# A change to a kernel

A Trainium2 kernel in raw Bass. Each change is traced through the code before it is run; then its result is given, and at the end why.

## The inputs

From the reference program:

~~~python
kernel_name = 'mk_adaln_d4_jaxref_r8_fcd7f0'
~~~

The reference program's inputs, by name, type and shape:

~~~text
L0_attn_hidden_states: float32 [2, 1024, 128]
L0_attn_W_in: float32 [512, 128]
L0_attn_conv_w: float32 [256, 1, 4]
L0_attn_conv_b: float32 [256]
L0_attn_W_x: float32 [40, 256]
L0_attn_W_dt: float32 [256, 8]
L0_attn_b_dt: float32 [256]
L0_attn_W_out: float32 [128, 256]
L0_attn_A_log: float32 [256, 16]
L0_attn_D: float32 [256]
L0_ffn_w_gate: float32 [352, 128]
L0_ffn_w_up: float32 [352, 128]
L0_ffn_w_down: float32 [128, 352]
L0_c: float32 [2, 128]
L0_wmod: float32 [128, 768]
L1_attn_W_q: float32 [128, 128]
L1_attn_b_q: float32 [128]
L1_attn_W_k: float32 [128, 128]
L1_attn_b_k: float32 [128]
L1_attn_W_v: float32 [128, 128]
L1_attn_b_v: float32 [128]
L1_attn_W_o: float32 [128, 128]
L1_attn_b_o: float32 [128]
L1_ffn_weight: float32 [128, 128]
L1_ffn_aux_weight1: float32 [128, 128]
L1_ffn_aux_weight2: float32 [128, 128]
L1_ffn_bias: float32 [128]
L1_c: float32 [2, 128]
L1_wmod: float32 [128, 768]
L2_attn_w_qkv: float32 [128, 384]
L2_attn_w_out: float32 [128, 128]
L2_ffn_gate_w: float32 [8, 128]
L2_ffn_wi_gate: float32 [8, 512, 128]
L2_ffn_wi_up: float32 [8, 512, 128]
L2_ffn_wo: float32 [8, 128, 512]
L2_c: float32 [2, 128]
L2_wmod: float32 [128, 768]
L3_attn_Wq: float32 [128, 128]
L3_attn_Wk: float32 [128, 128]
L3_attn_Wv: float32 [128, 128]
L3_attn_Wo: float32 [128, 128]
L3_attn_lambda_q1: float32 [8]
L3_attn_lambda_k1: float32 [8]
L3_attn_lambda_q2: float32 [8]
L3_attn_lambda_k2: float32 [8]
L3_attn_ln_w: float32 [16]
L3_attn_ln_b: float32 [16]
L3_ffn_gate_w: float32 [128, 8]
L3_ffn_w1: float32 [8, 128, 512]
L3_ffn_w2: float32 [8, 512, 128]
L3_c: float32 [2, 128]
L3_wmod: float32 [128, 768]
~~~

## The kernel

This version passes the check below. Parts that the changes do not touch are left out, as marked.

~~~python
from contextlib import ExitStack
import numpy as np
import concourse.bass as bass
from concourse import mybir
ALU = mybir.AluOpType
ACT = mybir.ActivationFunctionType
F32 = mybir.dt.float32
BF16 = mybir.dt.bfloat16
U32 = mybir.dt.uint32
I32 = mybir.dt.int32
AX_X = mybir.AxisListType.X
P = 128
D = 128
B, S = 2, 1024
NTOK = B * S
NT = NTOK // P
TPB = S // P
CH = 512
NCH = NTOK // CH
TPC = CH // P
CPB = S // CH
NL = 4
LN_EPS = 1e-5
DI, DS, DTR, KC = 256, 16, 8, 4
ET = DI // P
FI, FB = 352, 16
# ... lines 27 to 30 left out
NH, DH = 16, 8
# ... lines 32 to 35 left out
LAMBDA_INIT = 0.8 - 0.6 * float(np.exp(-0.3 * 12))
L3_SCORE = float(D3) ** -0.25
L3_EPS = 1e-8
# ... lines 39 to 46 stand in the diff
class Tally:
    def __init__(self, sem):
        self.sem, self.n = sem, 0
    def up(self):
        self.n += 1
        return self.sem, 1
    def now(self):
        return self.sem, self.n
# ... lines 55 to 57 left out
def _program(nc, A, out, top):
    def sem(name):
        return top.enter_context(nc.semaphore(name))
    def sb(name, shape, dt=F32, ctx=top):
        return ctx.enter_context(nc.sbuf_tensor("sb_" + name, shape, dt))
    pe, dv, ac, gp, sp = nc.tensor, nc.vector, nc.scalar, nc.gpsimd, nc.sync
    ps = top.enter_context(nc.psum_tensor("ps", [P, 8, CH], F32))
    x = sb("x", [P, NT, D])
    hT = sb("hT", [P, NTOK])
    xn = sb("xn", [P, NT, D])
    ident = sb("ident", [P, P])
# ... lines 69 to 71 left out
    silc = sb("silc", [P, NL, B])
    stats = sb("stats", [P, NT, 6])
    meanvar = sb("meanvar", [P, NT, 2])
# ... lines 75 to 81 stand in the diff
    l1_rows3 = sb("l1_rows3", [96, 4 * D], BF16)
    l1_sel3 = sb("l1_sel3", [96, P], BF16)
    f0_ctx = ExitStack()
# ... lines 85 to 92 left out
    ld = {}
    def load(grp, pairs):
        if grp not in ld:
            ld[grp] = (sem("ld_" + grp), 16 * len(pairs))
        for dst, src in pairs:
            sp.dma_start(dst, src).then_inc(ld[grp][0], 16)
    def load_weights(grp, names):
        load(grp, [(w[n][:], A[n]) for n in names])
    v_step, a_step, g_step = Tally(sem("v_step")), Tally(sem("a_step")), Tally(sem("g_step"))
# ... lines 102 to 115 left out
    def x_ready(e, stage):
        e.wait_ge(ln_stat, NCH * (stage + 1))
    def deviations(stage, c):
        ts = slice(c * TPC, (c + 1) * TPC)
        gp.wait_ge(ln_stat, NCH * stage + c + 1)
        gp.tensor_scalar(rstd[:, ts], meanvar[:, ts, 1], LN_EPS, None, ALU.add).then_inc(*g_step.up())
        gp.wait_ge(*g_step.now())
        gp.tensor_tensor(rstd[:, ts], rstd[:, ts], half[:, ts], ALU.pow).then_inc(ln_rstd, 1)
    def normalise(stage, c):
        dv.wait_ge(ln_rstd, NCH * stage + c + 1)
# ... lines 126 to 129 left out
    def close_chunk(stage, c):
        dv.wait_ge(x_new, NCH * stage + c + 1)
# ... lines 132 to 136 left out
    def normalised(e, stage, c):
        e.wait_ge(ln_xn, NCH * stage + c + 1)
# ... lines 139 to 155 left out
    def fp4(src, dst, rows, nb, tmp, small):
# ... lines 157 to 159 left out
        blk = lambda a: a.rearrange("p (k i) -> p k i", i=FB)
        wide = lambda a: a.unsqueeze(2).to_broadcast([rows, nb, FB])
        dv.tensor_reduce(sc, blk(src), AX_X, ALU.max, apply_absolute_value=True).then_inc(*v_step.up())
# ... lines 163 to 173 left out
        dv.tensor_tensor(blk(v), blk(src), wide(rs), ALU.mult).then_inc(*v_step.up())
        yield
        dv.wait_ge(*v_step.now())
        dv.tensor_scalar(e.bitcast(U32), v.bitcast(U32), 0x7F800000, None, ALU.bitwise_and).then_inc(*v_step.up())
# ... lines 178 to 187 left out
        dv.tensor_tensor(v, v, e, ALU.subtract).then_inc(*v_step.up())
# ... lines 189 to 201 left out
    def sync_start():
        load("x", [(x[:], A["x"])])
        load("ident", [(ident[:], A["ident"])])
        for grp in ("mod", "f0", "l0"):
            load_weights(grp, [n for n in w if n.split("_")[1] == grp])
        load_weights("rest", [n for grp in ("l1", "l2", "f2", "l3") for n in w if n.split("_")[1] == grp])
        sp.dma_start(A["moe_y"].rearrange("(b p) r -> p b r", p=P),
                     A["c_f2_zero"].unsqueeze(1).to_broadcast([P, 2 * NT, D])).then_inc(moe_filled, 16)
    def scalar_start():
        ac.wait_ge(*ld["mod"])
        ac.activation(silc[:], w["c_mod_c"][:], ACT.Silu).then_inc(*a_step.up())
        ac.wait_ge(mod_mm, MOD_F)
        ac.activation(modF[:].rearrange("p l j b -> p (l j b)"), ps[:, 4, 0:NL * 4 * B], ACT.Copy).then_inc(mod_act, 1)
# ... lines 215 to 218 left out
        ac.activation(mod0[:, 0].rearrange("p b d -> p (b d)"), ps[:, 5, 0:B * D], ACT.Copy).then_inc(mod_act, 1)
# ... lines 220 to 223 left out
        ac.activation(twice, g_ps, ACT.Abs, scale=2.0).then_inc(mod_act, 1)
# ... lines 225 to 251 left out
    def tensor_gates():
        pe.wait_ge(mod_act, ACT_MOD0)
        rows = [(l, b, part) for l in range(NL) for part in (2, 5) for b in range(B)]
# ... lines 255 to 282 left out
    def layer0_mixer(ctx):
# ... lines 284 to 412 left out
        def tensor_scan():
# ... lines 414 to 423 left out
            def c_row(k, i):
                b, n = divmod(k, DS)
                row, hf = (DS + n, i) if i < CPB else (n, CPB - 1)
# ... lines 427 to 741 left out
    def gpsimd_layer1_constants():
        rows, wo = w["w_l1_rows"], w["w_l1_o"]
# ... lines 744 to 752 left out
        for r0 in (0, 32, 64):
            gp.memset(l1_sel3[r0:r0 + 1, :], 1.0)
        for r0, rest in ((32, 1), (64, 2)):
# ... lines 756 to 765 left out
    def layer0_ffn(ctx):
        G = TPC
        EARLY = (B - 1) * CPB
        NG = NT // G
        tmp = sb("f0_tmp", [P, 2, G * FI], ctx=ctx)
# ... lines 771 to 779 left out
        x_tr, xq, gu, silu, hid = sem("f0_xtr"), sem("f0_xq"), sem("f0_gu"), sem("f0_silu"), sem("f0_hid")
# ... lines 781 to 851 left out
        def tensor():
# ... lines 853 to 896 left out
            def keep_busy(at):
                pe.wait_ge(*at)
                for _ in range(3):
                    pe.matmul(ps[:, 0, 0:FI], ident[:], wguT[:, 0, :], start=True, stop=True)
# ... lines 901 to 963 left out
    def layer1_mixer(ctx):
        wq, wkv, wf, bq = w["w_l1_q"], w["w_l1_kv"], w["w_l1_ffn"], w["w_l1_bq"]
        decc, decr, blk = w["c_l1_decc"], w["c_l1_decr"], w["c_l1_blk"]
# ... lines 967 to 1199 left out
    def load_late(stage, groups):
        x_ready(sp, stage)
        for grp, names in groups:
            for name in names:
                w[name] = sb("s" + name, list(A[name].shape), A[name].dtype, ctx=last_ctx)
            load_weights(grp, names)
# ... lines 1206 to 1238 left out
    def layer2_mixer(ctx):
# ... lines 1240 to 1242 left out
        R = 9 * DH
        HG = 4
# ... lines 1245 to 1278 left out
        turns = [([(k - 1 - i, i) for i in (2, 1, 0) if 0 <= k - 1 - i < len(units)], k if k < len(units) else None)
# ... lines 1280 to 1282 left out
        for splits, _ in turns:
# ... lines 1284 to 1294 left out
        def order():
# ... lines 1296 to 1330 left out
            at_max, at_out, s_max, s_out = 0.0, 0.0, 0, 0
            gen_max, gen_out = maxima(0), None
            while s_out < NSET:
                if s_max < NSET and at_max < (at_out if gen_out else s_out) + LEAD:
                    step, at = next(gen_max)
# ... lines 1336 to 1344 left out
                step, at = next(gen_out)
# ... lines 1346 to 1358 left out
        for step in steps:
# ... lines 1360 to 1371 left out
        def tensor():
# ... lines 1373 to 1391 left out
            def maxima(n, s, group):
# ... lines 1393 to 1413 left out
                elif group[0] == "all":
                    _, t, _, key = group
                    for h in range(HG):
                        m = score(h // 2, h % 2 * 256, 256, h, t, key, True, True)
                else:
                    _, t, _, key, width, pair = group
# ... lines 1420 to 1423 left out
            for step in steps:
# ... lines 1425 to 1433 left out
                elif kind == "score":
                    _, _, qc, kt, h, q0, width = step
# ... lines 1436 to 1442 left out
                elif kind == "pv":
                    _, _, qc, kt, width = step
# ... lines 1445 to 1486 left out
        def scalar():
# ... lines 1488 to 1502 left out
            for step in steps:
                kind = step[0]
                if kind == "score":
                    _, s, qc, kt, h, q0, width = step
# ... lines 1507 to 1527 left out
        def vector():
# ... lines 1529 to 1546 left out
            def reduce_group(n, s, group):
                z, b0 = s % 2, n % 2 * 2
                blocks = ps[:, b0:b0 + 2, :].rearrange("p k (h n) -> p k h n", h=HG)
                if group[0] == "diagonals":
                    _, ta, tb = group
                    dst, src = mxp[:, z, 0, :, ta:tb + 1:tb - ta].rearrange("p h t -> p t h"), blocks
                elif group[0] in ("first", "tail"):
                    step = 1 if group[0] == "first" else 2
                    dst, src = mxp[:, z, 0:step + 1:step, :, group[1]], blocks
                elif group[0] == "all":
                    _, t, part_, _ = group
                    dst = mxp[:, z, part_, :, t]
                    src = ps[:, b0:b0 + 2, :].rearrange("p k (h n) -> p (k h) n", h=2)
                else:
                    _, t, part_, _, width, pair = group
# ... lines 1562 to 1615 left out
        def gpsimd():
# ... lines 1617 to 1643 left out
            for step in steps:
# ... lines 1645 to 1649 left out
                elif step[0] == "score" and step[4] == HG - 1:
                    _, _, qc, kt, _, _, _ = step
# ... lines 1652 to 1664 left out
        def sync():
# ... lines 1666 to 1671 left out
            def stack(s):
# ... lines 1673 to 1680 left out
                for a in range(3):
                    rows = slice(a * 3 * DH, (a + 1) * 3 * DH)
                    src = spill[0, h0:h0 + HG].rearrange("g d r n -> (d r) g n")[:, :, b * S:(b + 1) * S]
                    sp.dma_start(qs[i][rows], src).then_inc(stacked[i], 16)
                    for d in range(3):
                        rows = slice((a * 3 + d) * DH, (a * 3 + d + 1) * DH)
# ... lines 1687 to 1709 left out
    def layer3_mixer(ctx):
# ... lines 1711 to 1819 left out
        def vector():
# ... lines 1821 to 1830 left out
            def softmax(b):
# ... lines 1832 to 1836 left out
                wide = stf.unsqueeze(2).to_broadcast([P, TPB * 2 * H3, H3])
# ... lines 1838 to 1840 left out
                dv.tensor_reduce(stf, scf, AX_X, ALU.max).then_inc(soft, 1)
                dv.wait_ge(soft, n + 1)
                dv.tensor_tensor(scf, scf, wide, ALU.subtract).then_inc(soft, 1)
                dv.wait_ge(exped, EXP0 + b + 2)
                dv.tensor_reduce(stf, scf, AX_X, ALU.add).then_inc(soft, 1)
# ... lines 1846 to 1851 left out
                dv.tensor_tensor(scf, scf, wide, ALU.mult).then_inc(soft, 1)
# ... lines 1853 to 1855 left out
            def summed(dst, src, n):
                dv.wait_ge(prod_v, n)
                dv.tensor_reduce(dst, src, AX_X, ALU.add).then_inc(sum_v, 1)
# ... lines 1859 to 1902 left out
            for b in range(B):
# ... lines 1904 to 1909 left out
                dv.tensor_reduce(ss, xf(b), AX_X, ALU.add).then_inc(*v_step.up())
# ... lines 1911 to 1913 left out
            for b in range(B):
# ... lines 1915 to 1918 left out
                dv.tensor_tensor(af(b), af(b), ss.unsqueeze(2).to_broadcast([P, n, E3]), ALU.mult).then_inc(*v_step.up())
                dv.wait_ge(*v_step.now())
                dv.wait_ge(lam_v, LAM)
                dv.tensor_tensor(af(b), af(b), lb[:, 0, :].unsqueeze(1).to_broadcast([P, n, E3]), ALU.mult).then_inc(*v_step.up())
                dv.wait_ge(*v_step.now())
                dv.tensor_tensor(xf(b), af(b), lb[:, 1, :].unsqueeze(1).to_broadcast([P, n, E3]), ALU.add).then_inc(mixed, 1)
            project_vector(1, 6)
        def gpsimd():
            def pool_sums(src, dst):
                gp.tensor_tensor(src[:, :, 0:4], src[:, :, 0:4], src[:, :, 4:8], ALU.add).then_inc(*g_step.up())
                gp.wait_ge(*g_step.now())
                gp.tensor_tensor(src[:, :, 0:2], src[:, :, 0:2], src[:, :, 2:4], ALU.add).then_inc(*g_step.up())
                gp.wait_ge(*g_step.now())
                gp.tensor_tensor(dst, src[:, :, 0], src[:, :, 1], ALU.add).then_inc(sum_g, 1)
            gp.wait_ge(*ld["rest"])
# ... lines 1934 to 1964 left out
    rt_mm, rt_exp, rt_w, rt_ohb = sem("rt_mm"), sem("rt_exp"), sem("rt_w"), sem("rt_ohb")
    rt_owner, rt_at, rt_lo, rt_hi, rt_hot, rt_tables = (sem("rt_owner"), sem("rt_at"), sem("rt_lo"), sem("rt_hi"),
# ... lines 1967 to 1973 stand in the diff
    y_scaled, y_pair, y_gated = sem("moe_yscaled"), sem("moe_ypair"), sem("moe_ygated")
    MM_RANK, MM_TABLE = NCH + 1, NCH + 2
    def experts(ctx, l, gw, w_in, w_up, w_out, func, capacity, loads):
        nth = l - 2
        stage = 2 * l + 1
        mod_nth = 5 + 3 * nth
        gated_up = w_up is not None
# ... lines 1981 to 1990 stand in the diff
        td = sb(tag + "td", [P, NT], ctx=ctx)
        oh = sb(tag + "oh", [P, 2, NE, NT], BF16, ctx=ctx)
        run = sb(tag + "run", [P, 2, NE, NT], BF16, ctx=ctx)
        keep = sb(tag + "keep", [P, 2, NE, NT], ctx=ctx)
# ... lines 1995 to 2019 stand in the diff
        r0 = (NCH + 2) * nth
        lgp = lambda t: ps[:, 4 + t // TPC, t % TPC * NE:(t % TPC + 1) * NE]
# ... lines 2022 to 2028 stand in the diff
            for c in range(NCH):
                dv.wait_ge(rt_mm, r0 + c + 1)
# ... lines 2031 to 2038 left out
            for k in range(2):
                dv.tensor_tensor(oh[:, k].rearrange("p e t -> p t e"), iota[:].unsqueeze(1).to_broadcast([P, NT, NE]),
                                 idx[:, :, k].unsqueeze(2).to_broadcast([P, NT, NE]), ALU.is_equal).then_inc(rt_ohb, 1)
# ... lines 2042 to 2045 left out
            dv.tensor_tensor(td[:], top8[:, :, 1], top8[:, :, 0], ALU.subtract).then_inc(*v_step.up())
            td_at.append(v_step.now())
        def vector_weights():
            dv.wait_ge(rt_exp, nth + 1)
            dv.tensor_scalar(tw[:, :, 0], td[:], 1.0, None, ALU.add).then_inc(*v_step.up())
            dv.wait_ge(*v_step.now())
            dv.reciprocal(tw[:, :, 0], tw[:, :, 0]).then_inc(*v_step.up())
            dv.wait_ge(*v_step.now())
            dv.tensor_tensor(tw[:, :, 1], tw[:, :, 0], td[:], ALU.mult).then_inc(rt_w, 1)
        def vector_slots():
            rank = ps[:, 4, 0:n2].rearrange("p (k e t) -> p k e t", k=2, e=NE)
            total = ps[:, 5, 0:2 * NE].rearrange("p (k e) -> p k e", k=2)
            dv.wait_ge(rt_mm, r0 + MM_RANK)
            if capacity:
                dv.tensor_scalar(cnt[:, 0:2, :], total, float(capacity), None, ALU.min).then_inc(*v_step.up())
            else:
# ... lines 2062 to 2084 stand in the diff
            dv.tensor_tensor(pos[:], rank, base[:].unsqueeze(3).to_broadcast([P, 2, NE, NT]), ALU.add).then_inc(*v_step.up())
            dv.wait_ge(*v_step.now())
# ... lines 2087 to 2103 stand in the diff
            dv.wait_ge(*v_step.now())
            dv.tensor_scalar(sblk[:], slot[:], 1.0 / P, -1.0 / P - 0.5 + 0.5 / P, ALU.mult, ALU.add).then_inc(*v_step.up())
            dv.wait_ge(*v_step.now())
            dv.tensor_scalar(sblk[:], sblk[:], ROUND, None, ALU.add).then_inc(*v_step.up())
            dv.wait_ge(*v_step.now())
            dv.tensor_scalar(sblkb[:], sblk[:], ROUND, None, ALU.subtract).then_inc(*v_step.up())
# ... lines 2110 to 2117 stand in the diff
                for hf in range(2):
                    t0 = hf * HT
# ... lines 2120 to 2130 stand in the diff
            dv.tensor_scalar(tmp[:], hi, float(NT) + 0.5, float(-NT), ALU.is_gt, ALU.mult).then_inc(*v_step.up())
            at_tmp = v_step.now()
            dv.tensor_scalar(row[:], hi, 0.0, float(NOWHERE), ALU.is_equal, ALU.mult).then_inc(*v_step.up())
            at_row = v_step.now()
            dv.wait_ge(*at_lo)
            dv.tensor_scalar(tok[:], lo, -1.0, 0.0, ALU.add, ALU.max).then_inc(*v_step.up())
            dv.wait_ge(*at_tmp)
            dv.wait_ge(*v_step.now())
            dv.tensor_tensor(tok_i[:], tok[:], tmp[:], ALU.add).then_inc(rt_tables, 1)
            dv.wait_ge(*at_row)
# ... lines 2141 to 2152 stand in the diff
            def turned(c):
                normalised(pe, stage, c)
                for t in range(TPC):
                    i = pe.transpose(ps[:, c, t * P:(t + 1) * P], xn[:, c * TPC + t, :], ident[:])
                i.then_inc(ln_tr, 1)
            pe.wait_ge(*ld["rest"])
            def routed(c):
                features(pe, mod_nth, c)
                for t in range(c * TPC, (c + 1) * TPC):
                    i = pe.matmul(lgp(t), hT[:, t * P:(t + 1) * P], gw[:], start=True, stop=True)
                i.then_inc(rt_mm, 1)
            def back_to_rows(c):
                for t in range(TPC):
                    i = pe.transpose(ps[:, c, t * P:(t + 1) * P], hT[:, c * CH + t * P:c * CH + (t + 1) * P], ident[:])
# ... lines 2167 to 2180 left out
            pe.matmul(ps[:, 5, 0:2 * NE], w["c_f2_ones"][:], run[:, :, :, NT - 1].rearrange("p k e -> p (k e)"),
                      start=True, stop=True).then_inc(rt_mm, 1)
            for c in range(1, NCH):
                back_to_rows(c)
            for k in range(2):
                pe.wait_ge(rt_lo, 2 * nth + k + 1)
                pe.wait_ge(rt_hi, 2 * nth + k + 1)
# ... lines 2188 to 2200 stand in the diff
                if c == NCH - 2:
                    rows_evacuated(0)
            for c in range(1, NCH):
                rows_evacuated(c)
            ac.wait_ge(*td_at[0])
            ac.activation(td[:], td[:], ACT.Exp).then_inc(rt_exp, 1)
            ac.wait_ge(*ld["f2c"])
            for k in range(2):
                ac.wait_ge(rt_at, 2 * nth + k + 1)
                ac.activation(at_blk[:, k, :, 0, :], in_blk[:, k], ACT.Copy, scale=w["c_f2_ids"][:, 2 * NT:2 * NT + 1]).then_inc(rt_lo, 1)
        def sync_rows():
# ... lines 2212 to 2315 stand in the diff
                            .rearrange("(p t) d -> p t d", t=NT)[:, t0:t1, :]).then_inc(y_back[c], 16)
        def scalar_sums():
            for c in range(NCH):
                ac.wait_ge(rt_w, nth + 1)
                ac.wait_ge(y_back[c], 32 * (nth + 1))
                for t in range(c * TPC, (c + 1) * TPC):
                    i = ac.activation(rows[:, 0, t, :], rows[:, 0, t, :], ACT.Copy, scale=tw[:, t, 0:1])
                i.then_inc(y_scaled, 1)
        def gpsimd_sums():
            for c in range(NCH + 1):
                if c < NCH:
                    b = c * CH // S
                    y0 = rows[:, 0, c * TPC:(c + 1) * TPC, :]
                    gp.wait_ge(y_pair, NCH * nth + c + 1)
                    gp.tensor_tensor(y0, y0, gate[:, l, 1, b, :].unsqueeze(1).to_broadcast([P, TPC, D]), ALU.mult).then_inc(y_gated, 1)
                if l + 1 < NL and c > 0:
                    gp.wait_ge(y_gated, NCH * nth + min(c + 1, NCH))
                    deviations(stage + 1, c - 1)
        def vector_sums():
            def pair(c):
                dv.wait_ge(y_scaled, NCH * nth + c + 1)
                for t in range(c * TPC, (c + 1) * TPC):
                    i = dv.scalar_tensor_tensor(rows[:, 0, t, :], rows[:, 1, t, :], tw[:, t, 1:2], rows[:, 0, t, :], ALU.mult, ALU.add)
                i.then_inc(y_pair, 1)
            pair(0)
            for c in range(NCH):
                ts = slice(c * TPC, (c + 1) * TPC)
                if c + 1 < NCH:
                    pair(c + 1)
                dv.wait_ge(y_gated, NCH * nth + c + 1)
# ... lines 2346 to 2353 stand in the diff
        gpsimd_tables()
        tensor_routing()
        scalar_routing()
# ... lines 2357 to 2380 stand in the diff
        layer3_mixer(ctx)
    with ExitStack() as ctx:
        experts(ctx, 3, w["w_l3_gw"], w["w_f3_in"], None, w["w_f3_out"], ACT.Gelu, None, ("f3",))
# ... lines 2384 to 2388 left out
    for grp in ld:
        sp.wait_ge(*ld[grp])
    sp.wait_ge(stored, 16 * NCH)
    last_ctx.close()
def laid_out(inp):
# ... lines 2394 to 2436 left out
    freq = (f(1.0) / f(10000.0) ** (np.arange(0, DH, 2, dtype=f) / f(DH))).astype(f)
    ang = (np.arange(S, dtype=f)[:, None] * freq[None, :]).astype(f)
# ... lines 2439 to 2441 left out
    later = np.triu(np.ones((P, P)), 1) * NEG
# ... lines 2443 to 2445 left out
    out["w_f2_in"] = np.ascontiguousarray(inp["L2_ffn_wi_gate"].transpose(2, 0, 1))
    out["w_f2_up"] = np.ascontiguousarray(inp["L2_ffn_wi_up"].transpose(2, 0, 1))
# ... lines 2448 to 2454 stand in the diff
    W = {n: inp["L3_attn_" + n] for n in ("Wq", "Wk", "Wv")}
    pair = np.arange(D).reshape(-1, 2)[:, ::-1].reshape(-1)
# ... lines 2457 to 2461 left out
    freq = (f(1.0) / f(10000.0) ** (np.arange(0, D3, 2, dtype=f) / f(D3))).astype(f)
    ang = np.repeat((np.arange(S, dtype=f)[:, None] * freq[None, :]).astype(f), 2, 1)
    sign = np.tile(np.array([-1.0, 1.0], f), D3 // 2)
    tab = np.stack([np.cos(ang), np.sin(ang) * sign], 1).astype(f)
    out["c_l3_rope"] = np.ascontiguousarray(tab.reshape(TPB, P, 2, D3).transpose(1, 0, 2, 3))
# ... lines 2467 to 2485 left out
~~~

## The check

Each version is built for the chip and then run in the instruction-level simulator with its race detector on. The run must end, and the outputs must be finite and agree with the reference within bounds. A version can fail by a data race, a semaphore race, a deadlock, NaN or inf, wrong values, a read of memory that it has not written, or a refusal by the build. The simulator fills memory that was never written with NaN and refuses most reads of bytes that still belong to an earlier tile. The race detector takes semaphore waits and drains, with what follows from them, as order. Queue order serves between TensorE's matmuls and transposes, except in the row-tile case below; on another engine it does not order a compute instruction's write after an earlier compute instruction's read, whatever the distance. It also counts as data races, when nothing orders them, two engines on one PSUM bank and 32-partition quadrant, reads included; two matmuls from different row tiles of one tiling mode into one bank and quadrant; and two Pool instructions in which different Q7 cores both read or both write the same 16 partitions, the cores being counted from each operand's start partition. A wait on an engine's compute instruction covers its earlier compute instructions. Most reads of SBUF or PSUM bytes last written under another tensor's name are refused, padding included.

## Change 1, to the kernel above

~~~diff
--- before.py
+++ after.py
@@ -39,8 +39,9 @@
 NE, FE = 8, 512
 FT = FE // P
 CAPACITY = 320
-NBLK = (2 * NTOK + NE * (P - 1)) // P
-NBUF, QBUF = 3, 6
+NSLOT = 2 * NTOK // P
+NPASS = NSLOT + NE - 1
+NBUF, QBUF, XBUF = 3, 6, 16
 LEAD = 1.3
 NOWHERE = 1 << 20
 ROUND = 1.5 * 2.0 ** 23
@@ -75,7 +76,7 @@
     half = sb("half", [P, NT])
     rstd = sb("rstd", [P, NT])
     w = {}
-    late = ("w_f2_in", "w_f2_up", "w_f2_out", "c_f2_zero", "c_f2_iota", "c_f2_ids", "c_f2_block")
+    late = ("w_f2_in", "w_f2_up", "w_f2_out", "c_f2_zero", "c_f2_iota", "c_f2_ids", "c_f2_pass")
     for name in A:
         if name[:2] in ("w_", "c_") and name.split("_")[1] not in ("mod", "f3") and name not in late:
             w[name] = sb("s" + name, list(A[name].shape), A[name].dtype)
@@ -1967,7 +1968,7 @@
                                                         sem("rt_hot"), sem("rt_tables"))
     rows_tr, rows_out, h_put = sem("moe_rtr"), sem("moe_rout"), sem("moe_put")
     s_in = [sem(f"moe_in{j}") for j in range(QBUF)]
-    s_out = [sem(f"moe_out{j}") for j in range(NBUF)]
+    s_out = sem("moe_out")
     s_tr, s_x, s_up, s_act, s_gated = sem("moe_tr"), sem("moe_x"), sem("moe_up"), sem("moe_act"), sem("moe_gated")
     s_wu, s_wd, s_dn, s_y = sem("moe_wu"), sem("moe_wd"), sem("moe_dn"), sem("moe_y")
     y_back = [sem(f"moe_back{c}") for c in range(NCH)]
@@ -1981,10 +1982,10 @@
         h_rows, ysum = A["moe_h"], A["moe_y"]
         tag = f"f{l}_"
         rows = sb(tag + "rows", [P, 2, NT, D], ctx=ctx)
+        y_all = rows[:].rearrange("p k t d -> p (k t) d")
+        xr = hT[:].rearrange("p (z n) -> p z n", z=XBUF)
         in_q = sb(tag + "inq", [P, QBUF, D], ctx=ctx)
-        xT = sb(tag + "xT", [P, NBUF, P], ctx=ctx)
         hid = sb(tag + "hid", [P, NBUF, FE], ctx=ctx)
-        yb = sb(tag + "yb", [P, NBUF, D], ctx=ctx)
         top8 = sb(tag + "top", [P, NT, NE], ctx=ctx)
         idx = sb(tag + "idx", [P, NT, NE], U32, ctx=ctx)
         tw = sb(tag + "tw", [P, NT, 2], ctx=ctx)
@@ -1995,25 +1996,34 @@
         kept = sb(tag + "kept", [P, 2, NE, NT], ctx=ctx)
         pos = sb(tag + "pos", [P, 2, NE, NT], ctx=ctx)
         cnt = sb(tag + "cnt", [P, 3, NE], ctx=ctx)
-        blk = sb(tag + "blk", [P, 4, NE], ctx=ctx)
+        ones = sb(tag + "ones", [P, NE], ctx=ctx)
+        cum = sb(tag + "cum", [P, NE], ctx=ctx)
+        edge = sb(tag + "edge", [P, 2, NE], ctx=ctx)
+        ends = sb(tag + "ends", [P, NE], ctx=ctx)
+        jump = sb(tag + "jump", [P, 3, NE - 1], ctx=ctx)
         base = sb(tag + "base", [P, 2, NE], ctx=ctx)
-        cmp_ = sb(tag + "cmp", [1, NBLK, NE], ctx=ctx)
-        ofb = sb(tag + "ofb", [1, NBLK], ctx=ctx)
+        past_end = sb(tag + "pend", [P, NPASS, NE - 1], ctx=ctx)
+        jumps = sb(tag + "jumps", [P, 2, NPASS, NE - 1], ctx=ctx)
+        ofp = sb(tag + "ofp", [P, 4, NPASS], ctx=ctx)
+        block_f = sb(tag + "blockf", [P, NPASS], ctx=ctx)
+        mask = sb(tag + "mask", [P, 2, NPASS], ctx=ctx)
         slot = sb(tag + "slotf", [P, 2, NT], ctx=ctx)
-        owner = sb(tag + "owner", [1, NBLK], I32, ctx=ctx)
+        owner = sb(tag + "owner", [1, NPASS], I32, ctx=ctx)
+        x_at = sb(tag + "xat", [1, NPASS], I32, ctx=ctx)
+        y_at = sb(tag + "yat", [1, NPASS], I32, ctx=ctx)
         sblk = sb(tag + "sblk", [P, 2, NT], ctx=ctx)
         sblkb = sb(tag + "sblkb", [P, 2, NT], BF16, ctx=ctx)
         off = sb(tag + "soff", [P, 2, NT], BF16, ctx=ctx)
-        in_blk = sb(tag + "inblk", [P, 2, NT, NBLK], BF16, ctx=ctx)
-        at_blk = sb(tag + "atblk", [P, 2, NT, 2, NBLK], BF16, ctx=ctx)
+        in_blk = sb(tag + "inblk", [P, 2, NT, NSLOT], BF16, ctx=ctx)
+        at_blk = sb(tag + "atblk", [P, 2, NT, 2, NSLOT], BF16, ctx=ctx)
         shared = sb(tag + "shared", [P, 4 * FE], ctx=ctx)
         own = shared[:].rearrange("p (z n f) -> p z n f", z=2, n=2)
-        ids = sb(tag + "idsf", [P, 2, NBLK], ctx=ctx)
-        row = sb(tag + "row", [P, NBLK], ctx=ctx)
-        tok = sb(tag + "tok", [P, NBLK], ctx=ctx)
-        tmp = sb(tag + "tmp", [P, NBLK], ctx=ctx)
-        row_i = sb(tag + "rowi", [P, NBLK], I32, ctx=ctx)
-        tok_i = sb(tag + "toki", [P, NBLK], I32, ctx=ctx)
+        ids = sb(tag + "idsf", [P, 2, NSLOT], ctx=ctx)
+        row = sb(tag + "row", [P, NSLOT], ctx=ctx)
+        tok = sb(tag + "tok", [P, NSLOT], ctx=ctx)
+        tmp = sb(tag + "tmp", [P, NSLOT], ctx=ctx)
+        row_i = sb(tag + "rowi", [P, NSLOT], I32, ctx=ctx)
+        tok_i = sb(tag + "toki", [P, NSLOT], I32, ctx=ctx)
         at_off = shared[:].bitcast(BF16).rearrange("p (k t n) -> p k t n", k=2, t=NT)
         n2 = 2 * NT * NE
         HT = NT // 2
@@ -2022,7 +2032,7 @@
         def vector_router():
             iota = w["c_l0_iota"]
             dv.memset(keep[:], 1.0).then_inc(*v_step.up())
-            dv.memset(blk[:, 3, :], 1.0).then_inc(*v_step.up())
+            dv.memset(ones[:], 1.0).then_inc(*v_step.up())
             dv.wait_ge(*v_step.now())
             dv.memset(keep[:, :, :, 0:1], 0.0).then_inc(*v_step.up())
             at_keep = v_step.now()
@@ -2062,23 +2072,13 @@
                 dv.tensor_copy(cnt[:, 0:2, :], total).then_inc(*v_step.up())
             dv.wait_ge(*v_step.now())
             dv.tensor_tensor(cnt[:, 2, :], cnt[:, 0, :], cnt[:, 1, :], ALU.add).then_inc(*v_step.up())
-            dv.wait_ge(*v_step.now())
-            dv.tensor_scalar(blk[:, 0, :], cnt[:, 2, :], 1.0 / P, (P - 1) / P - 0.5 + 0.5 / P,
-                             ALU.mult, ALU.add).then_inc(*v_step.up())
-            at_blocks = v_step.now()
+            at_count = v_step.now()
             if capacity:
                 dv.scalar_tensor_tensor(kept[:], rank, float(capacity), oh[:], ALU.is_le, ALU.mult).then_inc(*v_step.up())
-            dv.wait_ge(*at_blocks)
-            dv.tensor_scalar(blk[:, 0, :], blk[:, 0, :], ROUND, None, ALU.add).then_inc(*v_step.up())
-            dv.wait_ge(*v_step.now())
-            dv.tensor_scalar(blk[:, 0, :], blk[:, 0, :], ROUND, None, ALU.subtract).then_inc(*v_step.up())
-            dv.wait_ge(*v_step.now())
-            dv.tensor_tensor_scan(blk[:, 2, :], blk[:, 3, :], blk[:, 0, :], 0.0, ALU.mult, ALU.add).then_inc(*v_step.up())
-            at_last.append(v_step.now())
-            dv.wait_ge(*v_step.now())
-            dv.tensor_tensor(blk[:, 1, :], blk[:, 2, :], blk[:, 0, :], ALU.subtract).then_inc(*v_step.up())
-            dv.wait_ge(*v_step.now())
-            dv.tensor_scalar(base[:, 0, :], blk[:, 1, :], float(P), float(P), ALU.mult, ALU.add).then_inc(*v_step.up())
+            dv.wait_ge(*at_count)
+            dv.tensor_tensor_scan(cum[:], ones[:], cnt[:, 2, :], 0.0, ALU.mult, ALU.add).then_inc(*v_step.up())
+            dv.wait_ge(*v_step.now())
+            dv.scalar_tensor_tensor(base[:, 0, :], cum[:], float(P), cnt[:, 2, :], ALU.add, ALU.subtract).then_inc(*v_step.up())
             dv.wait_ge(*v_step.now())
             dv.tensor_tensor(base[:, 1, :], base[:, 0, :], cnt[:, 0, :], ALU.add).then_inc(*v_step.up())
             dv.wait_ge(*v_step.now())
@@ -2087,17 +2087,61 @@
             dv.tensor_tensor(pos[:], pos[:], (kept if capacity else oh)[:], ALU.mult).then_inc(*v_step.up())
             dv.wait_ge(*v_step.now())
             dv.tensor_reduce(slot[:], pos[:].rearrange("p k e t -> p k t e"), AX_X, ALU.add).then_inc(*v_step.up())
-        def vector_owner():
-            wide_e = blk[0:1, 2, :].unsqueeze(1).to_broadcast([1, NBLK, NE])
-            wide_b = w["c_f2_block"][:].unsqueeze(2).to_broadcast([1, NBLK, NE])
-            dv.wait_ge(*at_last[0])
-            dv.tensor_tensor(cmp_[:], wide_e, wide_b, ALU.is_le).then_inc(*v_step.up())
-            dv.wait_ge(*v_step.now())
-            dv.tensor_reduce(ofb[:], cmp_[:], AX_X, ALU.add).then_inc(*v_step.up())
-            dv.wait_ge(*v_step.now())
-            dv.tensor_scalar(ofb[:], ofb[:], float(NE - 1), None, ALU.min).then_inc(*v_step.up())
-            dv.wait_ge(*v_step.now())
-            dv.tensor_copy(owner[:], ofb[:]).then_inc(rt_owner, 1)
+        def vector_passes():
+            wide = [P, NPASS, NE - 1]
+            dv.tensor_scalar(edge[:, 0, :], base[:, 0, :], 1.0 / P, -1.5 + 0.5 / P, ALU.mult, ALU.add)
+            dv.tensor_scalar(edge[:, 1, :], cum[:], 1.0 / P, (P - 1) / P - 0.5 + 0.5 / P,
+                             ALU.mult, ALU.add).then_inc(*v_step.up())
+            dv.wait_ge(*v_step.now())
+            dv.tensor_scalar(edge[:], edge[:], ROUND, None, ALU.add).then_inc(*v_step.up())
+            dv.wait_ge(*v_step.now())
+            dv.tensor_scalar(edge[:], edge[:], ROUND, None, ALU.subtract).then_inc(*v_step.up())
+            dv.wait_ge(*v_step.now())
+            dv.tensor_tensor(ends[:], edge[:, 1, :], edge[:, 0, :], ALU.subtract).then_inc(*v_step.up())
+            dv.tensor_tensor(jump[:, 0, :], edge[:, 1, 0:NE - 1], edge[:, 0, 1:], ALU.subtract).then_inc(*v_step.up())
+            dv.wait_ge(*v_step.now())
+            dv.tensor_tensor_scan(ends[:], ones[:], ends[:], 0.0, ALU.mult, ALU.add).then_inc(*v_step.up())
+            dv.wait_ge(*v_step.now())
+            dv.tensor_tensor(past_end[:], ends[:, 0:NE - 1].unsqueeze(1).to_broadcast(wide),
+                             w["c_f2_pass"][:].unsqueeze(2).to_broadcast(wide), ALU.is_le).then_inc(*v_step.up())
+            at_past = v_step.now()
+            dv.wait_ge(*at_past)
+            dv.tensor_reduce(ofp[:, 0], past_end[:], AX_X, ALU.add).then_inc(*v_step.up())
+            at_owner = v_step.now()
+            dv.tensor_tensor(jumps[:, 0], past_end[:], jump[:, 0:1, :].to_broadcast(wide), ALU.mult).then_inc(*v_step.up())
+            at_jumps = v_step.now()
+            dv.wait_ge(*at_owner)
+            dv.tensor_copy(owner[:], ofp[0:1, 0]).then_inc(rt_owner, 1)
+            dv.wait_ge(*at_jumps)
+            dv.tensor_reduce(ofp[:, 1], jumps[:, 0], AX_X, ALU.add).then_inc(*v_step.up())
+            dv.wait_ge(*v_step.now())
+            dv.tensor_tensor(block_f[:], w["c_f2_pass"][:], ofp[:, 1], ALU.subtract).then_inc(*v_step.up())
+            at_block.append(v_step.now())
+        def vector_places():
+            dv.wait_ge(*at_block[0])
+            dv.tensor_copy(x_at[:], block_f[0:1]).then_inc(*v_step.up())
+            dv.tensor_scalar(y_at[:], block_f[0:1], float(NSLOT - 1), None, ALU.min).then_inc(*v_step.up())
+            dv.wait_ge(*v_step.now())
+            dv.tensor_scalar(x_at[:].bitcast(U32), x_at[:].bitcast(U32), XBUF - 1, None,
+                             ALU.bitwise_and).then_inc(rt_owner, 1)
+        def vector_masks():
+            wide = [P, 2, NPASS, NE - 1]
+            dv.tensor_copy(jump[:, 1, :], cnt[:, 2, 0:NE - 1]).then_inc(*v_step.up())
+            dv.tensor_copy(jump[:, 2, :], cnt[:, 2, 1:]).then_inc(*v_step.up())
+            dv.tensor_scalar(block_f[:], block_f[:], float(P), w["c_f2_ids"][:, 2 * NT:2 * NT + 1],
+                             ALU.mult, ALU.add).then_inc(*v_step.up())
+            dv.wait_ge(*v_step.now())
+            dv.tensor_tensor(jumps[:], past_end[:].unsqueeze(1).to_broadcast(wide),
+                             jump[:, 1:3, :].unsqueeze(2).to_broadcast(wide), ALU.mult).then_inc(*v_step.up())
+            dv.wait_ge(*v_step.now())
+            dv.tensor_reduce(ofp[:, 2:4], jumps[:], AX_X, ALU.add).then_inc(*v_step.up())
+            dv.wait_ge(*v_step.now())
+            dv.tensor_tensor(mask[:, 0], block_f[:], ofp[:, 2], ALU.is_ge).then_inc(*v_step.up())
+            dv.scalar_tensor_tensor(mask[:, 1], block_f[:], cnt[:, 2, 0:1], ofp[:, 3],
+                                    ALU.subtract, ALU.is_lt).then_inc(*v_step.up())
+            dv.wait_ge(*v_step.now())
+            dv.tensor_tensor(mask[:, 0], mask[:, 0], mask[:, 1], ALU.mult).then_inc(*v_step.up())
+            at_mask.append(v_step.now())
         def vector_tables():
             iota = w["c_f2_iota"]
             dv.wait_ge(*ld["f2c"])
@@ -2110,8 +2154,8 @@
             dv.tensor_scalar(sblk[:], sblk[:], ROUND, None, ALU.subtract).then_inc(*v_step.up())
             dv.wait_ge(*v_step.now())
             for k in range(2):
-                dv.tensor_tensor(in_blk[:, k], iota[:, 0:NBLK].unsqueeze(1).to_broadcast([P, NT, NBLK]),
-                                 sblkb[:, k].unsqueeze(2).to_broadcast([P, NT, NBLK]), ALU.is_equal).then_inc(rt_at, 1)
+                dv.tensor_tensor(in_blk[:, k], iota[:, 0:NSLOT].unsqueeze(1).to_broadcast([P, NT, NSLOT]),
+                                 sblkb[:, k].unsqueeze(2).to_broadcast([P, NT, NSLOT]), ALU.is_equal).then_inc(rt_at, 1)
             dv.scalar_tensor_tensor(off[:], sblk[:], -float(P), slot[:], ALU.mult, ALU.add).then_inc(*v_step.up())
             dv.wait_ge(*v_step.now())
             for k in range(2):
@@ -2120,11 +2164,10 @@
                     dv.tensor_tensor(at_off[:, k, t0:t0 + HT, :], iota[:].unsqueeze(1).to_broadcast([P, HT, P]),
                                      off[:, k, t0:t0 + HT].unsqueeze(2).to_broadcast([P, HT, P]),
                                      ALU.is_equal).then_inc(rt_hot, 1)
-            vector_owner()
-            vector_weights()
+            vector_passes()
             lo, hi = ids[:, 0], ids[:, 1]
             dv.wait_ge(rt_mm, r0 + MM_TABLE)
-            dv.tensor_copy(ids[:].rearrange("p a b -> p (a b)"), ps[:, 5, 0:2 * NBLK]).then_inc(*v_step.up())
+            dv.tensor_copy(ids[:].rearrange("p a b -> p (a b)"), ps[:, 5, 0:2 * NSLOT]).then_inc(*v_step.up())
             dv.wait_ge(*v_step.now())
             dv.scalar_tensor_tensor(lo, lo, float(NT), hi, ALU.mult, ALU.add).then_inc(*v_step.up())
             at_lo = v_step.now()
@@ -2141,12 +2184,13 @@
             dv.scalar_tensor_tensor(row[:], tmp[:], float(-(NTOK - NT) // NT), row[:], ALU.mult, ALU.add).then_inc(*v_step.up())
             dv.wait_ge(*v_step.now())
             dv.scalar_tensor_tensor(row_i[:], lo, -1.0, row[:], ALU.add, ALU.add).then_inc(rt_tables, 1)
+            vector_places()
         def gpsimd_tables():
             gp.wait_ge(*ld["f2c"])
             for k in range(2):
                 gp.wait_ge(rt_at, 2 * nth + k + 1)
                 gp.tensor_tensor(at_blk[:, k, :, 1, :], in_blk[:, k],
-                                 w["c_f2_ids"][:, k * NT:(k + 1) * NT].unsqueeze(2).to_broadcast([P, NT, NBLK]),
+                                 w["c_f2_ids"][:, k * NT:(k + 1) * NT].unsqueeze(2).to_broadcast([P, NT, NSLOT]),
                                  ALU.mult).then_inc(rt_hi, 1)
                 gp.wait_ge(rt_hi, 2 * nth + k + 1)
         def tensor_routing():
@@ -2188,13 +2232,13 @@
                 for hf in range(2):
                     pe.wait_ge(rt_hot, 4 * nth + 2 * k + hf + 1)
                     for t in range(hf * HT, (hf + 1) * HT):
-                        i = pe.matmul(ps[:, 5, 0:2 * NBLK], at_off[:, k, t, :], at_blk[:, k, t].rearrange("p a b -> p (a b)"),
+                        i = pe.matmul(ps[:, 5, 0:2 * NSLOT], at_off[:, k, t, :], at_blk[:, k, t].rearrange("p a b -> p (a b)"),
                                       start=k + t == 0, stop=k == 1 and t == NT - 1)
             i.then_inc(rt_mm, 1)
         def scalar_routing():
             def rows_evacuated(c):
                 ac.wait_ge(rows_tr, NCH * nth + c + 1)
-                ac.activation(rows[:, 0, c * TPC:(c + 1) * TPC, :], ps[:, c, :].rearrange("p (t d) -> p t d", d=D),
+                ac.activation(rows[:, 1, c * TPC:(c + 1) * TPC, :], ps[:, c, :].rearrange("p (t d) -> p t d", d=D),
                               ACT.Copy).then_inc(rows_out, 1)
             for c in range(NCH):
                 modulate_chunk(l, 1, mod_nth, c)
@@ -2212,104 +2256,124 @@
             for c in range(NCH):
                 sp.wait_ge(rows_out, NCH * nth + c + 1)
                 sp.dma_start(h_rows.rearrange("(p t) d -> p t d", t=NT)[:, c * TPC:(c + 1) * TPC, :],
-                             rows[:, 0, c * TPC:(c + 1) * TPC, :]).then_inc(h_put, 16)
-        def past(e, sem_, k, back=0):
-            if k - back >= 0:
-                e.wait_ge(sem_, nth * NBLK + k - back + 1)
-        def past_dma(e, sems, k, back=0):
-            if k - back >= 0:
-                n = len(sems)
-                j = (k - back) % n
-                before = nth * len(range(j, NBLK, n))
-                e.wait_ge(sems[j], (before + (k - back) // n + 1) * 16)
-        def blocks(step, most):
-            for s in range(-most, NBLK):
-                step(s)
-        def inside(k):
-            return 0 <= k < NBLK
-        def expert_of(e, k):
-            return e.value_load(owner[0:1, k:k + 1], min_val=0, max_val=NE - 1)
-        def tensor_block(s):
-            k = s + 2
-            if inside(k):
-                past_dma(pe, s_in, k)
-                past(pe, s_x, k, 1)
-                pe.transpose(ps[:, 6, 0:P], in_q[:, k % QBUF, 0:D], ident[:]).then_inc(s_tr, 1)
-            k = s + 1
-            if inside(k):
-                past(pe, s_x, k)
-                past(pe, s_gated, k, 2)
+                             rows[:, 1, c * TPC:(c + 1) * TPC, :]).then_inc(h_put, 16)
+        def past_block(e, sem_, k):
+            if k >= 0:
+                e.wait_ge(sem_, nth * NSLOT + k + 1)
+        def past_pass(e, sem_, k):
+            if k >= 0:
+                e.wait_ge(sem_, nth * NPASS + k + 1)
+        def gathered(e, k):
+            j = k % QBUF
+            before = nth * len(range(j, NSLOT, QBUF))
+            e.wait_ge(s_in[j], (before + k // QBUF + 1) * 16)
+        def inside(i):
+            return 0 <= i < NPASS
+        turn_step = [k - 2 - min(5, max(k - 2, 0) // 4) for k in range(NSLOT)]
+        turns = lambda s: [k for k in range(NSLOT) if turn_step[k] == s]
+        TURN_BANK = (6, 5)
+        def at_index(e, table, i, n):
+            return e.value_load(table[0:1, i:i + 1], min_val=0, max_val=n - 1)
+        def tensor_step(s):
+            for k in turns(s):
+                gathered(pe, k)
+                past_block(pe, s_x, k - 2)
+                pe.transpose(ps[:, TURN_BANK[k % 2], 0:P], in_q[:, k % QBUF, 0:D], ident[:]).then_inc(s_tr, 1)
+            i = s + 1
+            if inside(i):
+                r = at_index(pe, x_at, i, XBUF)
+                past_block(pe, s_x, min(i, NSLOT - 1))
+                past_pass(pe, s_gated, i - 2)
                 for n in range(2 if gated_up else 1):
-                    past(pe, s_wu if gated_up and n == 0 else s_wd, k)
+                    past_pass(pe, s_wu if gated_up and n == 0 else s_wd, i)
                     for f in range(FT):
                         fs = slice(f * P, (f + 1) * P)
-                        m = pe.matmul(ps[:, 2 * (k % 2) + n, fs], own[:, k % 2, n, fs], xT[:, k % NBUF, :],
+                        m = pe.matmul(ps[:, 2 * (i % 2) + n, fs], own[:, i % 2, n, fs], xr[:, bass.ds(r, 1), :],
                                       start=True, stop=True)
                 m.then_inc(s_up, 1)
-            k = s
-            if inside(k):
-                e = expert_of(pe, k)
-                past(pe, s_gated, k)
-                past(pe, s_y, k, 1)
+            i = s
+            if inside(i):
+                e = at_index(pe, owner, i, NE)
+                past_pass(pe, s_gated, i)
+                past_pass(pe, s_y, i - 1)
                 for f in range(FT):
-                    m = pe.matmul(ps[:, 7, 0:D], hid[:, k % NBUF, f * P:(f + 1) * P],
+                    m = pe.matmul(ps[:, 7, 0:D], hid[:, i % NBUF, f * P:(f + 1) * P],
                                   w_out[:, bass.ds(e, 1), f, :], start=f == 0, stop=f == FT - 1)
                 m.then_inc(s_dn, 1)
-        def scalar_block(s):
-            def own_weights(k):
-                e = expert_of(ac, k)
-                past(ac, s_up, k, 2)
-                ac.activation(own[:, k % 2, 0, :], w_in[:, bass.ds(e, 1), :], ACT.Copy).then_inc(s_wu, 1)
-            k = s + 2
-            if inside(k):
-                if gated_up and k == 0:
-                    own_weights(0)
-                    own_weights(1)
-                past(ac, s_tr, k)
-                past(ac, s_up, k, NBUF)
-                ac.activation(xT[:, k % NBUF, :], ps[:, 6, 0:P], ACT.Copy).then_inc(s_x, 1)
-                if gated_up and k >= 2:
-                    own_weights(k)
-            k = s + 1
-            if inside(k):
-                past(ac, s_up, k)
-                past(ac, s_dn, k, NBUF)
-                ac.activation(hid[:, k % NBUF, :], ps[:, 2 * (k % 2), :], func).then_inc(s_act if gated_up else s_gated, 1)
-        def vector_block(s):
-            k = s + 2
-            if inside(k):
-                e = expert_of(dv, k)
-                past(dv, s_up, k, 2)
-                dv.tensor_copy(own[:, k % 2, int(gated_up), :],
+        def scalar_step(s):
+            def own_weights(i):
+                e = at_index(ac, owner, i, NE)
+                past_pass(ac, s_up, i - 2)
+                ac.activation(own[:, i % 2, 0, :], w_in[:, bass.ds(e, 1), :], ACT.Copy).then_inc(s_wu, 1)
+            if gated_up and s == -2:
+                own_weights(0)
+                own_weights(1)
+            for k in turns(s):
+                past_block(ac, s_tr, k)
+                past_pass(ac, s_up, k - XBUF + NE - 1)
+                ac.activation(xr[:, k % XBUF, :], ps[:, TURN_BANK[k % 2], 0:P], ACT.Copy).then_inc(s_x, 1)
+            i = s + 2
+            if gated_up and 2 <= i < NPASS:
+                own_weights(i)
+            i = s + 1
+            if inside(i):
+                past_pass(ac, s_up, i)
+                past_pass(ac, s_dn, i - NBUF)
+                ac.activation(hid[:, i % NBUF, :], ps[:, 2 * (i % 2), :], func).then_inc(s_act if gated_up else s_gated, 1)
+        def vector_step(s):
+            i = s + 2
+            if inside(i):
+                e = at_index(dv, owner, i, NE)
+                past_pass(dv, s_up, i - 2)
+                dv.tensor_copy(own[:, i % 2, int(gated_up), :],
                                (w_up if gated_up else w_in)[:, bass.ds(e, 1), :]).then_inc(s_wd, 1)
-            k = s + 1
-            if gated_up and inside(k):
-                past(dv, s_act, k)
-                dv.tensor_tensor(hid[:, k % NBUF, :], hid[:, k % NBUF, :], ps[:, 2 * (k % 2) + 1, :],
+            if s == -1:
+                vector_weights()
+                vector_masks()
+                dv.wait_ge(h_put, 16 * NCH * (nth + 1))
+                dv.wait_ge(*at_zero[0])
+                dv.wait_ge(*at_mask[0])
+            i = s + 1
+            if gated_up and inside(i):
+                past_pass(dv, s_act, i)
+                dv.tensor_tensor(hid[:, i % NBUF, :], hid[:, i % NBUF, :], ps[:, 2 * (i % 2) + 1, :],
                                  ALU.mult).then_inc(s_gated, 1)
-            k = s
-            if inside(k):
-                past(dv, s_dn, k)
-                past_dma(dv, s_out, k, NBUF)
-                dv.tensor_copy(yb[:, k % NBUF, :], ps[:, 7, 0:D]).then_inc(s_y, 1)
+            i = s
+            if inside(i):
+                if i < NT:
+                    dv.memset(y_all[:, NT + i, :], 0.0).then_inc(*v_step.up())
+                    at_zero.append(v_step.now())
+                b = at_index(dv, y_at, i, NSLOT)
+                past_pass(dv, s_dn, i)
+                past_pass(dv, s_y, i - 1)
+                dv.wait_ge(*at_zero[-1])
+                y_ = y_all[:, bass.ds(b, 1), :].rearrange("p b d -> p (b d)")
+                dv.scalar_tensor_tensor(y_, ps[:, 7, 0:D], mask[:, 0, i:i + 1], y_, ALU.mult, ALU.add).then_inc(s_y, 1)
+        def gpsimd_zeros():
+            x_ready(gp, stage)
+            gp.memset(rows[:, 0], 0.0).then_inc(*g_step.up())
+            at_zero.append(g_step.now())
         def gpsimd_blocks():
-            gp.wait_ge(rt_tables, 2 * (nth + 1))
+            gp.wait_ge(rt_tables, 2 * nth + 1)
             gp.wait_ge(moe_filled, 16)
             gp.wait_ge(h_put, 16 * NCH * (nth + 1))
-            for s in range(NBLK + QBUF - 1):
-                if s < NBLK:
-                    past(gp, s_tr, s, QBUF)
-                    gp.indirect_dma_start(in_q[:, s % QBUF, :], None, h_rows,
-                                          bass.IndirectOffsetOnAxis(ap=tok_i[:, s:s + 1], axis=0)).then_inc(s_in[s % QBUF], 16)
-                k = s - QBUF + 1
-                if k >= 0:
-                    past(gp, s_y, k)
-                    gp.indirect_dma_start(ysum, bass.IndirectOffsetOnAxis(ap=row_i[:, k:k + 1], axis=0),
-                                          yb[:, k % NBUF, :], None, bounds_check=2 * NTOK - 1, oob_is_err=False
-                                          ).then_inc(s_out[k % NBUF], 16)
+            def gather(k):
+                past_block(gp, s_tr, k - QBUF)
+                gp.indirect_dma_start(in_q[:, k % QBUF, :], None, h_rows,
+                                      bass.IndirectOffsetOnAxis(ap=tok_i[:, k:k + 1], axis=0)).then_inc(s_in[k % QBUF], 16)
+            def scatter(k):
+                past_pass(gp, s_y, k + NE - 1)
+                gp.indirect_dma_start(ysum, bass.IndirectOffsetOnAxis(ap=row_i[:, k:k + 1], axis=0),
+                                      y_all[:, k, :], None, bounds_check=2 * NTOK - 1, oob_is_err=False).then_inc(s_out, 16)
+            for k in range(NT):
+                gather(k)
+            gp.wait_ge(rt_tables, 2 * (nth + 1))
+            for k in range(NSLOT):
+                scatter(k)
+                if NT + k < NSLOT:
+                    gather(NT + k)
         def rows_back(e, k):
-            for j in range(NBUF):
-                e.wait_ge(s_out[j], (nth + 1) * NBLK // NBUF * 16)
+            e.wait_ge(s_out, (nth + 1) * NSLOT * 16)
             for c in range(NCH):
                 t0, t1 = c * TPC, (c + 1) * TPC
                 e.dma_start(rows[:, k, t0:t1, :], ysum[k * NTOK:(k + 1) * NTOK, :]
@@ -2346,8 +2410,9 @@
                 dv.tensor_tensor(x[:, ts, :], x[:, ts, :], rows[:, 0, ts, :], ALU.add).then_inc(x_new, 1)
                 if l + 1 < NL:
                     close_chunk(stage, c)
-        td_at, at_last = [], []
+        td_at, at_block, at_mask, at_zero = [], [], [], []
         x_ready(sp, stage)
+        gpsimd_zeros()
         vector_router()
         vector_slots()
         vector_tables()
@@ -2357,24 +2422,24 @@
         sync_rows()
         gpsimd_blocks()
         for grp in loads:
-            pe.wait_ge(*ld[grp])
-        for grp in loads:
-            for e in (ac, dv):
+            for e in (pe, ac, dv):
                 e.wait_ge(*ld[grp])
-        ac.wait_ge(rt_tables, 2 * (nth + 1))
-        pe.wait_ge(rt_owner, nth + 1)
+        OWNER, PLACES = 2 * nth + 1, 2 * (nth + 1)
+        ac.wait_ge(rt_owner, OWNER)
+        pe.wait_ge(rt_owner, PLACES)
         pe.wait_ge(rt_tables, 2 * (nth + 1))
         pe.wait_ge(rows_out, NCH * (nth + 1))
-        dv.wait_ge(rt_tables, 2 * (nth + 1))
-        blocks(tensor_block, 2)
-        blocks(scalar_block, 2)
-        blocks(vector_block, 2)
+        dv.wait_ge(rt_owner, PLACES)
+        for s in range(-2, NPASS):
+            tensor_step(s)
+            scalar_step(s)
+            vector_step(s)
         rows_back(sp, 0)
         rows_back(ac, 1)
         scalar_sums()
         gpsimd_sums()
         vector_sums()
-    load_late(5, (("f2c", ("c_f2_iota", "c_f2_ids", "c_f2_block")), ("f2o", ("w_f2_out",)), ("f3", ("w_f3_in", "w_f3_out"))))
+    load_late(5, (("f2c", ("c_f2_iota", "c_f2_ids", "c_f2_pass")), ("f2o", ("w_f2_out",)), ("f3", ("w_f3_in", "w_f3_out"))))
     with ExitStack() as ctx:
         experts(ctx, 2, w["w_f2_gw"], w["w_f2_in"], w["w_f2_up"], w["w_f2_out"], ACT.Silu, CAPACITY, ("f2i", "f2o"))
     with ExitStack() as ctx:
@@ -2448,7 +2513,7 @@
     out["w_f2_out"] = np.ascontiguousarray(inp["L2_ffn_wo"].transpose(0, 2, 1).reshape(NE, FT, P, D).transpose(2, 0, 1, 3))
     out["c_f2_upper"] = (np.triu(np.ones((P, P))) - 1.0).astype(bf)
     out["c_f2_ones"] = np.ones((P, P)).astype(bf)
-    out["c_f2_block"] = np.arange(NBLK, dtype=f).reshape(1, -1)
+    out["c_f2_pass"] = np.tile(np.arange(NPASS, dtype=f), (P, 1))
     out["c_f2_ids"] = np.concatenate([np.tile(np.arange(1, 2 * NT + 1, dtype=f), (P, 1)), np.arange(P, dtype=f).reshape(P, 1)], 1)
     out["c_f2_iota"] = np.tile(np.arange(1, P + 1, dtype=f), (P, 1)).astype(bf)
     out["c_f2_zero"] = np.zeros((P, D), f)
~~~

### Trace

1. The diff, in order.
- Constants: NBLK (39) becomes NSLOT = 4096/128 = 32 blocks and NPASS = 39 passes. XBUF = 16.
- `c_f2_block` becomes `c_f2_pass`, [128, 39].
- `s_out` becomes one semaphore. `xr` views `hT` as 16 blocks of 128, and `y_all` views `rows` as 32 blocks. `xT` and `yb` go.
- New small tiles: ones, cum, edge, ends, jump, past_end, jumps, ofp, block_f, mask, x_at, y_at. The tables shrink to 32 columns.
- Slots are packed without padding. `vector_passes`, `vector_places` and `vector_masks` replace `vector_owner`, and `vector_weights` moves into the steps.
- Row evacuation and `h_put` use `rows[:, 1]`; `gpsimd_zeros` clears `rows[:, 0]`.
- The step functions run over passes, transposes use banks 6 and 5, and DVE accumulates into `y_all`.
- Start waits change: ac takes `rt_owner` at OWNER, while pe and dv take PLACES.

2. Space. `xT` and `yb` (3072 bytes), `cmp_` (1248) and about 1344 bytes of the in_blk/at_blk tables leave. past_end (1092), jumps (2184), ofp (624), mask (312) and other small tiles arrive. There is no growth to worry about.

3. Pass arithmetic. `base[:,0]` = cum + 128 - cnt = start + 128. edge 0 = start/128 - 0.5 + 1/256, rounded, which is floor(start/128). For start = 127 this is 0.496, giving 0. edge 1 at cum = 128 is 1.496, giving 1; at 129 it is 1.504, giving 2, so it is the ceiling. Passes total at most 32 + 7 = 39 = NPASS. A jump is 1 where two experts share a block and 0 where the boundary is aligned, so block b satisfies i - 7 <= b <= i. The masks compare 128b + p with the sum of earlier counts and with that sum plus the expert's own count. Both bounds are right, and the spare passes get mask 0.

4. Can a pass read an `xr` slot that has been replaced? ac writes block k after `past_pass(ac, s_up, k - XBUF + NE - 1)`, which is pass k-9. Block k-16 has its last pass at (k-16)+7 = k-9. For k = 16 the wait is on pass 7; for k = 31, on pass 22. PE waits `past_block(pe, s_x, min(i, NSLOT - 1))`, and b <= i. A spare b = 32 reads slot 0, holding finite block-16 data, masked. The older `hT` reads by PE precede the transposes counted by `s_tr`, on which ac waits.

5. `y_all`. Blocks 0-15 are cleared by the Pool memset, and DVE waits `*at_zero[0]`. Block 16+i is cleared at pass i after the `h_put` wait, and b <= i means block 16 is touched no earlier than pass 16. Each accumulate waits for the latest zero and for `s_y` of i-1. Scatter k waits for pass k+7; the last, k = 31, waits for pass 38. Clamped spares touch only block 31, so nothing is written behind a scatter.

6. PSUM. Transposes alternate banks 6 and 5, and transpose k waits for `s_x` of k-2, so ac has emptied that bank. The DVE copy of bank 5 precedes `rt_tables`, on which pe waits. Bank 7 is guarded by `s_y` of i-1 and `s_dn`. In the accumulate, only one tensor input is PSUM.

7. DMA side. Gathers start at `rt_tables` 2*nth+1, incremented by `tok_i`; scatters wait for 2*(nth+1), incremented by `row_i`. Gather k waits for `s_tr` of k-6 before refilling in_q. All `s_out` increments are awaited in full: 32*16 for the first layer.

8. Now the removed waits. The old code had `ac.wait_ge(rt_tables, 2 * (nth + 1))` before ac's block work. The new one has `ac.wait_ge(rt_owner, OWNER)` with OWNER = 1 at nth = 0. What else did the old wait hold back? ac's first action in layer 2, where `gated_up` is true, is at s = -2: `own_weights(0)` and `own_weights(1)`. They execute `ac.activation(own[:, i % 2, 0, :], ...)`. `past_pass(ac, s_up, i - 2)` has -2 and -1, so it emits no wait.

9. `own` and `at_off` are both views of `shared`, which holds 4*512 = 2048 floats, that is 4096 bf16. `own[:,0,0,:]` is floats 0-511, bf16 0-1023: `at_off` with k = 0, t = 0..7. `own[:,1,0,:]` is floats 1024-1535, bf16 2048-3071: k = 1, t = 0..7. The table matmul reads exactly those: `pe.matmul(ps[:, 5, 0:2 * NSLOT], at_off[:, k, t, :], ...)`.

10. Is the end of those matmuls ordered before ac's write? Their completion is signalled by the last `i.then_inc(rt_mm, 1)`, the MM_TABLE value. DVE waits for it with `dv.wait_ge(rt_mm, r0 + MM_TABLE)`, but that line stands after `vector_passes()`. Inside `vector_passes`, `dv.tensor_copy(owner[:], ofp[0:1, 0]).then_inc(rt_owner, 1)` gives ac its value 1. Everything DVE waited on before is `v_step`, the rank matmuls and earlier items; `rt_hot` only says DVE has written `at_off`. So `rt_owner` = 1 carries no knowledge of PE's table reads.

11. Could another ac wait supply it? In scalar_routing ac waits `ln_tr` (in `modulate_chunk`), `rows_tr`, `td_at`, `ld["f2c"]` and `rt_at`. The transposes counted by `ln_tr` and `rows_tr` precede the table matmuls, and the rest come from DVE or loads. The start waits add `ld["f2i"]` and `ld["f2o"]`; the printed `f2o` load is issued from `load_late(5, ...)` before this stage. The `f2i` load is in lines not printed, but experts' own table matmuls cannot precede a weight load issued before the call. No path from the table matmuls reaches ac before `own_weights(0)`. The first `s_tr` wait comes later in that step loop.

12. The other writer of `own`, `dv.tensor_copy(own[:, i % 2, int(gated_up), :], ...)`, follows DVE's MM_TABLE wait, so it is ordered. In layer 3 ac does not write `own`. Only ac's layer-2 weight copies are open: a write against an earlier read on another engine, and the Trainium skill's architecture overview says the engines run in parallel and synchronize only through semaphores.

13. Weighing. The pass arithmetic, `xr` reuse, zeroing, masks and PSUM banks all close. The one open place is ac overwriting `shared` under PE's table reads. It is unordered on every schedule, so a race detector should report it whatever the timing; wrong tables would only follow if the overlap really occurs. No build fault or deadlock was found ahead of it. The forecast is a data race in layer 2's experts, between the table matmuls and the first two weight copies.

Verdict before the run: it fails with a data race (chance of passing: 6 in 100).

### Result

The version failed with a data race.

~~~text
RaceCondition: Single-core race (core 0)
WRITE(sb_f2_shared) without proper synchronization with prior op READ(sb_f2_shared) which is PE instruction #2361, but this WRITE is only synchronized with PE instructions through #2360.
Prior Instruction I-10653 :  PE Matmult wait:S[rt_hot]>=1 out=[dt.float32@ps_set+2560:[[4096, 128], [1, 64]]] in=[dt.bfloat16@sb_f2_atblk_set:[[2048, 128], [1, 64]], dt.bfloat16@sb_f2_shared_set:[[4096, 128], [1, 128]]] start_tensor_calc=True stop_tensor_calc=False tile_size=(128, 128) tile_position=(0, 0) 
Current Instruction I-11003 : ACT Activation out=[dt.float32@sb_f2_shared_set:[[2048, 128], [1, 512]]] in=[dt.float32@sb_sw_f2_in_set:R[Activation_tmp_11001][[4096, 128], [1, 512]], 0, 1, 0] func=ActivationFunctionType.Copy  update:S[moe_wu]++1
~~~

## Trying a fix

Steps 8 to 10 found this. ACT I-11003 copies floats 0-511 of `sb_f2_shared` as `own_weights(0)`; PE #2361 (I-10653), waiting `rt_hot` >= 1, is the first table matmul reading those bytes. ACT is ordered only through #2360. It needs the MM_TABLE wait.

~~~diff
--- before.py
+++ after.py
@@ -2427,4 +2427,5 @@
         OWNER, PLACES = 2 * nth + 1, 2 * (nth + 1)
         ac.wait_ge(rt_owner, OWNER)
+        ac.wait_ge(rt_mm, r0 + MM_TABLE)
         pe.wait_ge(rt_owner, PLACES)
         pe.wait_ge(rt_tables, 2 * (nth + 1))
~~~

The added wait counts the increment on the last table matmul, so every read of `at_off`, and through `rt_hot` the DVE writes before it, precedes both ACT copies. ACT has already issued the `rt_lo` work that PE needs, so no cycle arises, and DVE uses the same count. The remaining risk is a second fault hidden behind this one, in the dynamic block accumulation or the late transposes; none shows in the printed lines. Chance of passing: 82 in 100.

The patched version passed the check.

The pass confirms that ordering ScalarE after MM_TABLE removes the reported race; the patched version was not run on a chip. It cures the fault, giving up the overlap of ScalarE's first weight copies with the table reads; for those two copies ScalarE still need not wait for `tok_i` and `row_i`. "It needs the MM_TABLE wait" is too narrow: the dropped `ac.wait_ge(rt_tables, 2 * (nth + 1))` would also serve, with more order.

## Why change 1 failed

The deciding rule is the one that the Trainium skill's architecture overview gives: engines are ordered only by semaphores. In the passing kernel the removed `ac.wait_ge(rt_tables, 2 * (nth + 1))` protected these bytes, because DVE raises `rt_tables` only after `dv.wait_ge(rt_mm, r0 + MM_TABLE)`. A chip is exposed too: weights over unread one-hot data would corrupt the gather and scatter indices (not run).

The trace in hindsight. The forecast of a data race was right, and by the real cause; steps 8 to 10 decided it.

Step 11 is false where it says "experts' own table matmuls cannot precede a weight load issued before the call". Python call order is not execution order: the `f2o` load is queued on sync behind `f2c`, and no printed wait keeps the table matmuls behind its completion. The same step's "before this stage" is also wrong, since `load_late(5, ...)` first waits `x_ready(sp, 5)`, and 5 is this stage. Its conclusion holds. Its `f2i` remark rested on left-out lines; the message settles that doubt, as no path reached ScalarE.

The closures in steps 3 to 7 agree with the patched version's pass.

To carry over. When a start wait is replaced by an earlier signal, list what the old semaphore implied through its producer's own waits. Check this above all where the released engine writes a buffer that is a second view of one another engine still reads.
